# A change to a kernel

A Trainium2 kernel in Tile. Each change is traced through the code before it is run; then its result is given, and at the end why.

## The inputs

From the reference program:

~~~python
kernel_name = 'mk_seq_postln_d1_jaxref_r4_a7640d'
_drawn_inputs = setup_inputs
def setup_inputs(seed: int=0):
    np.random.seed(seed)
    _w = jnp.asarray
    def _L0_attn_setup():
        import jax, jax.numpy as jnp
        import numpy as np
        B, S, D, H = (2, 512, 512, 16)
        HD = D // H
        key = jax.random.key(seed)
        kx, kq, kk, kv, ko = jax.random.split(key, 5)
        scale = 1.0 / np.sqrt(D)
        return {'x': jax.random.normal(kx, (B, S, D), dtype=jnp.float32), 'wq': jax.random.normal(kq, (D, D), dtype=jnp.float32) * scale, 'wk': jax.random.normal(kk, (D, D), dtype=jnp.float32) * scale, 'wv': jax.random.normal(kv, (D, D), dtype=jnp.float32) * scale, 'wo': jax.random.normal(ko, (D, D), dtype=jnp.float32) * scale}
    _L0_attn_in = _L0_attn_setup()
    def _L0_ffn_setup():
        import jax, jax.numpy as jnp
        import numpy as np
        RANK = 64
        SCALING = 1.0 / RANK
        TEMPERATURE = 1.0
        key = jax.random.key(seed)
        k_x, k_a, k_b, k_w = jax.random.split(key, 4)
        B_, S, D = (4, 512, 512)
        E, R, O = (8, RANK, 512)
        x = jax.random.normal(k_x, (B_, S, D), dtype=jnp.float32)
        A = jax.random.normal(k_a, (E, R, D), dtype=jnp.float32) * (1.0 / np.sqrt(D))
        Bw = jax.random.normal(k_b, (E, O, R), dtype=jnp.float32) * 0.02
        Wr = jax.random.normal(k_w, (E, D), dtype=jnp.float32) * (1.0 / np.sqrt(D))
        br = jnp.zeros((E,), dtype=jnp.float32)
        return {'x': x, 'A': A, 'B': Bw, 'Wr': Wr, 'br': br}
    _L0_ffn_in = _L0_ffn_setup()
    _d = {'L0_attn_x': _L0_attn_in['x'], 'L0_attn_wq': _L0_attn_in['wq'], 'L0_attn_wk': _L0_attn_in['wk'], 'L0_attn_wv': _L0_attn_in['wv'], 'L0_attn_wo': _L0_attn_in['wo'], 'L0_ffn_A': _L0_ffn_in['A'], 'L0_ffn_B': _L0_ffn_in['B'], 'L0_ffn_Wr': _L0_ffn_in['Wr'], 'L0_ffn_br': _L0_ffn_in['br']}
    _x0 = _d['L0_attn_x']
    _d['L0_attn_x'] = jax.random.normal(jax.random.fold_in(jax.random.key(seed), 1), (4, 1024, 512), dtype=_x0.dtype)
    del _x0
    return _d
def setup_inputs(seed=0):
    import zlib
    import numpy as np
    out = dict(_drawn_inputs(seed))
    spreads = {'L0_ffn_br': (0.0, 0.8)}
    factors = {'L0_ffn_A': 8.0, 'L0_ffn_B': 8.0, 'L0_ffn_Wr': 8.0}
    for name, (base, spread) in spreads.items():
        noise = np.random.default_rng([zlib.crc32(name.encode()), seed]).standard_normal(out[name].shape)
        drawn = base * np.exp(spread * noise) if base else spread * noise
        out[name] = jnp.asarray(drawn.astype(out[name].dtype))
    for name, factor in factors.items():
        out[name] = (out[name] * factor).astype(out[name].dtype)
    return out
~~~

## The kernel

This version passes the check below.

~~~python
from contextlib import ExitStack
import concourse.bass as bass
import concourse.tile as tile
from concourse import mybir
from concourse.bass import ts
from concourse.masks import make_identity
from concourse._compat import with_exitstack
F32 = mybir.dt.float32
BF16 = mybir.dt.bfloat16
AF = mybir.ActivationFunctionType
ALU = mybir.AluOpType
AX = mybir.AxisListType
PSUM = bass.MemoryType.PSUM
P = 128
HD = 32
GH = P // HD
QC = 256
NP = 3
EPS = 1e-5
def keep_order(tc):
    last = {}
    for i in list(tc.nc.cur_bb.bb.instructions):
        if i.engine in last:
            tc.add_manual_dep(
                i,
                last[i.engine].name,
                mybir.DependencyInfo(mybir.DependencyClass.NoSync, mybir.DependencyReason.DATA),
                reason="program order",
            )
        last[i.engine] = i
@with_exitstack
def attention_then_experts(
    ctx: ExitStack,
    tc: tile.TileContext,
    x: bass.AP,
    xt: bass.AP,
    wq: bass.AP,
    wk: bass.AP,
    wv: bass.AP,
    wo: bass.AP,
    wa: bass.AP,
    wb: bass.AP,
    wr: bass.AP,
    br: bass.AP,
    out: bass.AP,
    rank: int,
):
    nc = tc.nc
    pe, act, dve, pool, sync = nc.tensor, nc.scalar, nc.vector, nc.gpsimd, nc.sync
    B, S, D = x.shape
    E = wr.shape[1]
    C = D // P
    NK = S // P
    NQ = S // QC
    TQ = QC // P
    NS = 2 * NK
    HT = NK // 2
    assert E * rank == D and P % rank == 0 and NS == NQ * NK // 2
    scaling = 1.0 / rank
    const = ctx.enter_context(tc.tile_pool(name="const", bufs=1))
    work = ctx.enter_context(tc.tile_pool(name="work", bufs=2))
    psum = ctx.enter_context(tc.tile_pool(name="psum", bufs=1, space=PSUM))
    banks = [psum.tile([P, 512], F32, tag=f"bank{i}", name=f"bank{i}") for i in range(8)]
    turn_of = [0]
    def bank():
        turn_of[0] += 1
        return banks[(turn_of[0] - 1) % len(banks)]
    def weight(name, src):
        w = const.tile([P, C, src.shape[1]], F32, tag=name, name=name)
        return w, lambda eng: eng.dma_start(w, src.rearrange("(c p) o -> p c o", p=P))
    def load_xt(b, n):
        t = work.tile([P, C, QC], F32, tag="xT", name="xT", bufs=3)
        sync.dma_start(t, xt[b].rearrange("(c p) s -> p c s", p=P)[:, :, ts(n, QC)])
        return t
    wq_sb, load_wq = weight("wq", wq)
    wk_sb, load_wk = weight("wk", wk)
    wv_sb, load_wv = weight("wv", wv)
    wo_sb, load_wo = weight("wo", wo)
    wr_sb, load_wr = weight("wr", wr)
    wa_sb, load_wa = weight("wa", wa)
    wb_sb, load_wb = weight("wb", wb)
    load_wq(sync)
    load_wk(act)
    ident = const.tile([P, P], F32, tag="ident", name="ident")
    make_identity(nc, ident)
    ident_b = const.tile([P, P], BF16, tag="ident_b", name="ident_b")
    pool.tensor_copy(ident_b, ident)
    ones_b = const.tile([P, P], BF16, tag="ones_b", name="ones_b")
    pool.memset(ones_b, 1.0)
    ones = const.tile([P, HD], F32, tag="ones", name="ones")
    pool.memset(ones, 1.0)
    power = const.tile([P, TQ], F32, tag="power", name="power")
    pool.memset(power, -0.5)
    rev = const.tile([P, TQ, E], F32, tag="rev", name="rev")
    for e in range(E):
        pool.memset(rev[:, :, e], float(E - e))
    expand_f = work.tile([NP * E, D], F32, tag="both", name="expand_f")
    pool.memset(expand_f, 0.0)
    for i in range(NP):
        pool.affine_select(
            out=expand_f.rearrange("p (e r) -> p e r", r=rank),
            in_=expand_f.rearrange("p (e r) -> p e r", r=rank),
            compare_op=ALU.not_equal,
            fill=1.0,
            base=-i * E,
            pattern=[[-1, E], [0, rank]],
            channel_multiplier=1,
        )
    expand = const.tile([NP * E, D], BF16, tag="expand", name="expand")
    pool.tensor_copy(expand, expand_f)
    spread_m = [const.tile([P, HT, GH, HD], BF16, tag=f"sm{i}", name=f"sm{i}") for i in range(2)]
    for t in spread_m:
        pool.memset(t, 0.0)
    load_wv(nc.gpsimd)
    load_wo(nc.gpsimd)
    load_wr(nc.gpsimd)
    load_wa(nc.gpsimd)
    load_wb(nc.gpsimd)
    br_sb = const.tile([P, E], F32, tag="br", name="br_sb")
    nc.gpsimd.dma_start(br_sb, br.to_broadcast((P, E)))
    def split(n, parts, name):
        pool.tensor_copy(parts[0], n)
        r = n
        for i in range(1, NP):
            rest = work.tile(list(n.shape), F32, tag=name, name=name, bufs=4)
            pool.tensor_tensor(rest, r, parts[i - 1], ALU.subtract)
            pool.tensor_copy(parts[i], rest)
            r = rest
    units = [(b, g) for b in range(B) for g in range(C)]
    qk, vS, mT, aT, top, probs, dens = {}, {}, {}, {}, {}, {}, {}
    def project_qk(u, n):
        b, g = units[u]
        s = {}
        def load():
            s["x"] = load_xt(b, n)
        def run():
            if n == 0:
                qk[u] = work.tile([P, 2, S], F32, tag="qk", name="qk", bufs=3)
            ps = bank()
            for i, w in enumerate((wq_sb, wk_sb)):
                for c in range(C):
                    pe.matmul(
                        ps[:, ts(i, QC)], w[:, c, ts(g, P)], s["x"][:, c, :], start=(c == 0), stop=(c == C - 1)
                    )
            act.copy(qk[u][:, :, ts(n, QC)], ps.rearrange("p (i q) -> p i q", q=QC))
        return load, run
    def project_v(b, n):
        s = {}
        def load():
            s["x"] = load_xt(b, n)
        def row(t):
            def f():
                if n == 0 and t == 0:
                    vS[b] = [work.tile([P, NK, D // 2], F32, tag="v", name="v", bufs=3) for _ in range(2)]
                ps = bank()
                for c in range(C):
                    pe.matmul(ps, s["x"][:, c, ts(t, P)], wv_sb[:, c, :], start=(c == 0), stop=(c == C - 1))
                for i in range(2):
                    act.copy(vS[b][i][:, n * TQ + t, :], ps[:, ts(i, D // 2)])
            return f
        return [(load if t == 0 else None, row(t)) for t in range(TQ)]
    def scores(u, s):
        t, n = divmod(s, 2)
        if s == 0:
            top[u] = work.tile([P, NK, GH, 2], F32, tag="top", name="top")
        tiles = [bank() for _ in range(GH)]
        for j, ps in enumerate(tiles):
            r = slice(j * HD, (j + 1) * HD)
            pe.matmul(ps, qk[u][r, 0, ts(t, P)], qk[u][r, 1, ts(n, 512)], start=True, stop=True)
        for j, ps in enumerate(tiles):
            dve.tensor_reduce(top[u][:, t, j, n : n + 1], ps, axis=AX.X, op=ALU.max, negate=True)
        if s % (NS // 2) == NS // 2 - 1:
            h = s // (NS // 2)
            m = work.tile([P, HT, GH], F32, tag="m", name="m")
            parts = [spread_m[h][:, :, :, i] for i in range(NP)]
            dve.tensor_reduce(m, top[u][:, ts(h, HT), :, :], axis=AX.X, op=ALU.min)
            split(m, parts, "mrest")
    def turn_m(u, h):
        ps = bank()
        for t in range(HT):
            pe.matmul(
                ps[:, ts(t, P)], spread_m[h][:, t, :, :].rearrange("p j i -> p (j i)"), ident_b, start=True, stop=True
            )
        mT[u, h] = work.tile([P, HT * P], BF16, tag="mT", name="mT", bufs=3)
        act.copy(mT[u, h], ps)
    def weigh(u, s):
        c, kp = divmod(s, NK // 2)
        h, off = divmod(c * QC, HT * P)
        tiles = [bank() for _ in range(GH)]
        rows = [slice(j * HD, (j + 1) * HD) for j in range(GH)]
        for j, ps in enumerate(tiles):
            r = slice(j * HD, j * HD + NP)
            pe.matmul(
                ps.rearrange("p (k q) -> p k q", q=QC),
                ones_b[r, :],
                mT[u, h][r, off : off + QC].unsqueeze(1).to_broadcast((NP, 2, QC)),
                start=True,
                stop=False,
            )
        for k in range(2):
            for r, ps in zip(rows, tiles):
                pe.matmul(
                    ps[:, ts(k, QC)],
                    qk[u][r, 1, ts(2 * kp + k, P)],
                    qk[u][r, 0, ts(c, QC)],
                    start=False,
                    stop=(k == 1),
                )
        pr = work.tile([P, 2, GH, QC], F32, tag="probs", name="probs", bufs=5)
        probs[u, c, kp] = pr
        for j, ps in enumerate(tiles):
            act.activation(pr[:, :, j, :], ps.rearrange("p (k q) -> p k q", q=QC), AF.Exp)
        if kp == 0:
            dens[u, c] = work.tile([P, GH * QC], F32, tag="dens", name="dens")
            pool.tensor_add(
                dens[u, c],
                pr[:, 0].rearrange("p j q -> p (j q)"),
                pr[:, 1].rearrange("p j q -> p (j q)"),
            )
        else:
            for k in range(2):
                pool.tensor_add(dens[u, c], dens[u, c], pr[:, k].rearrange("p j q -> p (j q)"))
    def combine(u, c):
        b, g = units[u]
        ps = bank()
        v = vS[b][g // 2]
        for k in range(NK):
            for j in range(GH):
                col = (g % 2) * P + j * HD
                pe.matmul(
                    ps[j * HD : (j + 1) * HD, 0:QC],
                    v[:, k, col : col + HD],
                    probs[u, c, k // 2][:, k % 2, j, :],
                    start=(k == 0),
                    stop=(k == NK - 1),
                )
        for j in range(GH):
            pe.matmul(
                ps[j * HD : (j + 1) * HD, QC : 2 * QC], ones, dens[u, c][:, ts(j, QC)], start=True, stop=True
            )
        both = work.tile([P, 2 * QC], F32, tag="both", name="both")
        act.copy(both, ps)
        dve.reciprocal(both[:, QC:], both[:, QC:])
        aT[b, g, c] = work.tile([P, QC], F32, tag="aT", name="aT", bufs=17)
        dve.tensor_mul(aT[b, g, c], both[:, :QC], both[:, QC:])
    def after(b, n, late=False):
        s = {"h": {}}
        every = (P, TQ, E)
        def load():
            for t in range(TQ):
                s["h"][t] = work.tile([P, D], F32, tag="h", name="h", bufs=6)
                sync.dma_start(s["h"][t], x[b, ts(n * TQ + t, P), :])
        def stats(t):
            if t == 0:
                s["mv"] = work.tile([P, TQ, 2], F32, tag="mv", name="mv")
            st = work.tile([P, 6], F32, tag="st", name="st")
            dve.bn_stats(st, s["h"][t])
            dve.bn_aggr(s["mv"][:, t, :], st)
            if t == TQ - 1:
                var = work.tile([P, TQ], F32, tag="var", name="var")
                pool.tensor_scalar_add(var, s["mv"][:, :, 1], EPS)
                s["rstd"] = work.tile([P, TQ], F32, tag="rstd", name="rstd")
                pool.tensor_tensor(s["rstd"], var, power, ALU.pow)
        def norm():
            for t in range(TQ):
                dve.tensor_scalar(
                    s["h"][t], s["h"][t], s["mv"][:, t, 0:1], s["rstd"][:, t : t + 1], ALU.subtract, ALU.mult
                )
        def project(t):
            def f():
                ps = bank()
                for c in range(C):
                    pe.matmul(ps, aT[b, c, n][:, ts(t, P)], wo_sb[:, c, :], start=(c == 0), stop=(c == C - 1))
                dve.tensor_add(s["h"][t], ps, s["h"][t])
                stats(t)
            return f
        def turn():
            if late:
                room = work.tile([P, 2, GH, QC], F32, tag="probs", name="room", bufs=5)
                s["hT"], s["u"] = room[:, 0], room[:, 1]
            else:
                s["hT"] = work.tile([P, C, QC], F32, tag="hT", name="hT", bufs=1)
            for t in range(TQ):
                ps = bank()
                for c in range(C):
                    pe.transpose(ps[:, ts(c, P)], s["h"][t][:, ts(c, P)], ident)
                act.copy(s["hT"][:, :, ts(t, P)], ps.rearrange("p (c q) -> p c q", q=P))
        def logits():
            ps = bank()[:, : TQ * E].rearrange("p (t e) -> p t e", e=E)
            for t in range(TQ):
                for c in range(C):
                    pe.matmul(
                        ps[:, t, :], s["hT"][:, c, ts(t, P)], wr_sb[:, c, :], start=(c == 0), stop=(c == C - 1)
                    )
            lg = s["lg"] = work.tile([P, TQ, E], F32, tag="lg", name="lg")
            dve.tensor_add(lg, ps, br_sb.unsqueeze(1).to_broadcast(every))
            best = work.tile([P, TQ], F32, tag="best", name="best")
            dve.tensor_reduce(best, lg, axis=AX.X, op=ALU.max)
            dve.tensor_sub(lg, lg, best.unsqueeze(2).to_broadcast(every))
            s["ex"] = work.tile([P, TQ, E], F32, tag="ex", name="ex")
            act.activation(s["ex"], lg, AF.Exp)
        def gate():
            lg = s["lg"]
            den = work.tile([P, TQ], F32, tag="den", name="den")
            dve.tensor_reduce(den, s["ex"], axis=AX.X, op=ALU.add)
            gt = work.tile([P, TQ], F32, tag="gate", name="gate")
            dve.reciprocal(gt, den)
            dve.tensor_scalar_mul(gt, gt, scaling)
            pick = work.tile([P, TQ, E], F32, tag="pick", name="pick")
            dve.tensor_scalar(pick, lg, 0.0, None, ALU.is_equal)
            dve.tensor_mul(pick, pick, rev)
            first = work.tile([P, TQ], F32, tag="first", name="first")
            dve.tensor_reduce(first, pick, axis=AX.X, op=ALU.max)
            dve.tensor_tensor(pick, pick, first.unsqueeze(2).to_broadcast(every), ALU.is_equal)
            dve.tensor_mul(pick, pick, gt.unsqueeze(2).to_broadcast(every))
            s["g3"] = work.tile([P, TQ, NP, E], BF16, tag="g3", name="g3")
            parts = [s["g3"][:, :, i, :] for i in range(NP)]
            split(pick, parts, "grest")
        def turn_gate():
            ps = bank()
            for t in range(TQ):
                pe.matmul(
                    ps[: NP * E, ts(t, P)],
                    s["g3"][:, t, :, :].rearrange("p i e -> p (i e)"),
                    ident_b,
                    start=True,
                    stop=True,
                )
            s["gT"] = work.tile([NP * E, QC], BF16, tag="gT", name="gT")
            act.copy(s["gT"], ps[: NP * E, :QC])
        def up(k2):
            def f():
                if k2 == 0 and not late:
                    s["u"] = work.tile([P, C, QC], F32, tag="u", name="u", bufs=1)
                u = s["u"][:, ts(k2, 2), :]
                pg, ps = bank(), bank()
                for i in range(2):
                    pe.matmul(pg[:, ts(i, QC)], expand[:, ts(2 * k2 + i, P)], s["gT"], start=True, stop=True)
                act.copy(u, pg.rearrange("p (i q) -> p i q", q=QC))
                for i in range(2):
                    for c in range(C):
                        pe.matmul(
                            ps[:, ts(i, QC)],
                            wa_sb[:, c, ts(2 * k2 + i, P)],
                            s["hT"][:, c, :],
                            start=(c == 0),
                            stop=(c == C - 1),
                        )
                dve.tensor_mul(u, ps.rearrange("p (i q) -> p i q", q=QC), u)
            return f
        def down(t):
            def f():
                ps = bank()
                for k in range(C):
                    pe.matmul(ps, s["u"][:, k, ts(t, P)], wb_sb[:, k, :], start=(k == 0), stop=(k == C - 1))
                dve.tensor_add(s["h"][t], ps, s["h"][t])
                stats(t)
            return f
        def store():
            norm()
            for t in range(TQ):
                sync.dma_start(out[b, ts(n * TQ + t, P), :], s["h"][t])
        first = [project(t) for t in range(TQ)]
        light = [norm, turn, logits, gate, turn_gate]
        second = [up(k) for k in range(C // 2)] + [down(t) for t in range(TQ)]
        return load, first, light, second, store
    steps = [(u, s) for u in range(-1, len(units)) for s in range(NS)]
    fill = {at: [] for at in range(len(steps) + NS)}
    small = {at: [] for at in range(len(steps) + 8 * NS)}
    early = {at: [] for at in range(len(steps) + NS)}
    def at(u, s):
        return (u + 1) * NS + s
    def put(where, load, run):
        fill[where].append(run)
        if load:
            early[max(where - 2, 0)].append(load)
    free = {u: [] for u in range(-1, len(units) + 1)}
    for u in range(-1, len(units)):
        slots = list(range(NS))
        if u >= 0:
            for c in range(NQ):
                where = at(u, (c + 1) * (NS // NQ))
                fill.setdefault(where, []).append(lambda u=u, c=c: combine(u, c))
            slots = [s for s in slots if s % (NS // NQ)]
        if u == -1:
            others = [p for n in range(NQ) for p in project_v(0, n)]
            others += [project_qk(1, n) for n in range(NQ)]
            for i, (load, run) in enumerate(others):
                put(at(-1, (i * NS) // len(others)), load, run)
            continue
        b, g = units[u]
        for n in range(NQ):
            if u + 2 < len(units):
                put(at(u, 4 * n + 1), *project_qk(u + 2, n))
        slots = [s for s in slots if s % 4 != 1]
        if g >= C // 2 and b + 1 < B:
            vs = [p for n in range(NQ) for p in project_v(b + 1, n)]
            mine = vs[(g - C // 2) * NK // 2 : (g - C // 2 + 1) * NK // 2]
            for i, p in enumerate(mine):
                put(at(u, 4 * i + 2), *p)
            slots = [s for s in slots if s % 4 != 2]
        free[u] = slots
    def pipeline(blocks):
        order = list(blocks[0][1])
        for i, blk in enumerate(blocks):
            if i + 1 < len(blocks):
                order += blocks[i + 1][1]
            order += blk[3]
        return order
    def place(blocks, places, delays):
        order = pipeline(blocks)
        seat = {}
        for where, run in zip(places, order):
            fill.setdefault(where, []).append(run)
            seat[id(run)] = where
        before = 0
        for load, first, light, second, store in blocks:
            early.setdefault(max(seat[id(first[0])] - 3, 0), []).append(load)
            w = max(seat[id(first[-1])], before) + 1
            before = seat[id(second[C // 2 - 1])]
            for i, f in enumerate(light):
                small.setdefault(w + delays[i], []).append(f)
            assert w + delays[-1] <= seat[id(second[0])], "too near"
            small.setdefault(seat[id(second[-1])] + 1, []).append(store)
    for b in range(1, B):
        places = [at(u, s) for u in range(b * C, (b + 1) * C) for s in free[u]]
        place([after(b - 1, n) for n in range(NQ)], places, (0, 1, 2, 3, 5))
    for n in range(NQ):
        load, run = project_qk(0, n)
        load()
        run()
    for i, (u, s) in enumerate(steps):
        for f in early.get(i, []):
            f()
        if u >= 0:
            weigh(u, s)
        if u + 1 < len(units):
            scores(u + 1, s)
        for h in range(2):
            if u + 1 < len(units) and s == h * (NS // 2) + NS // 2 - 1:
                small.setdefault(i + 3, []).insert(0, lambda u=u, h=h: turn_m(u + 1, h))
        for f in small.get(i, []):
            f()
        for f in fill.get(i, []):
            f()
    for f in small.get(len(steps), []) + fill.get(len(steps), []):
        f()
    blocks = [after(B - 1, n, late=True) for n in range(NQ)]
    order, loads = [], {0: [0, 1]}
    for n, part in ((0, 1), (1, 1), (2, 1), (0, 3), (1, 3), (3, 1), (2, 3), (3, 3)):
        if (n, part) in ((1, 1), (1, 3)):
            loads[len(order) + part // 2 * 2] = [n + 1 + part // 2]
        order += [(n, f) for f in blocks[n][part]]
    waiting = {}
    for i, (n, f) in enumerate(order):
        for k in loads.get(i, []):
            blocks[k][0]()
        if f is blocks[n][3][0]:
            for g in waiting.pop(n, []):
                g()
        f()
        for k in list(waiting):
            waiting[k].pop(0)()
            if not waiting[k]:
                del waiting[k]
        if f is blocks[n][1][-1]:
            waiting[n] = blocks[n][2][:-1] + [lambda: None, blocks[n][2][-1]]
        if f is blocks[n][3][-1]:
            waiting[n] = [blocks[n][4]]
    for g in sum(waiting.values(), []):
        g()
    keep_order(tc)
def kernel(
    L0_attn_x, L0_attn_wq, L0_attn_wk, L0_attn_wv, L0_attn_wo, L0_ffn_A, L0_ffn_B, L0_ffn_Wr, L0_ffn_br
):
    import numpy as np
    import concourse.bacc as bacc
    from concourse.bass_utils import run_bass_kernel_spmd
    x, A, Bw, br = (np.asarray(a) for a in (L0_attn_x, L0_ffn_A, L0_ffn_B, L0_ffn_br))
    E, R, D = A.shape
    layouts = {
        "x": x,
        "xt": x.transpose(0, 2, 1),
        "wq": np.asarray(L0_attn_wq).T,
        "wk": np.asarray(L0_attn_wk).T,
        "wv": np.asarray(L0_attn_wv).T,
        "wo": np.asarray(L0_attn_wo).T,
        "wa": A.reshape(E * R, D).T,
        "wb": Bw.transpose(0, 2, 1).reshape(E * R, -1),
        "wr": np.asarray(L0_ffn_Wr).T,
        "br": br.reshape(1, E),
    }
    nc = bacc.Bacc("TRN2", target_bir_lowering=False, num_devices=1)
    arrays, args = {}, []
    for name, a in layouts.items():
        a = np.ascontiguousarray(a)
        arrays[f"in_{name}"] = a
        args.append(nc.dram_tensor(f"in_{name}", a.shape, mybir.dt.from_np(a.dtype), kind="ExternalInput").ap())
    args.append(nc.dram_tensor("out_0", x.shape, F32, kind="ExternalOutput").ap())
    with tile.TileContext(nc) as tc:
        attention_then_experts(tc, *args, R)
    r = run_bass_kernel_spmd(nc, [arrays], core_ids=[0])
    return r.results[0]["out_0"]
~~~

## The check

Each version is built for the chip and then run in the instruction-level simulator with its race detector on. The run must end, and the outputs must be finite and agree with the reference within bounds. A version can fail by a data race, a semaphore race, a deadlock, NaN or inf, wrong values, a read of memory that it has not written, or a refusal by the build. The simulator fills memory that was never written with NaN and refuses most reads of bytes that still belong to an earlier tile. Tile gives a tile its slot at its first write; tiles of one tag take their slots in the order in which the code first writes them, while other ready work may be reordered; a deadlock over slots is found when the kernel is built.

## Change 1, to the kernel above

~~~diff
--- before.py
+++ after.py
@@ -54,11 +54,14 @@
     NQ = S // QC
     TQ = QC // P
     NS = 2 * NK
-    HT = NK // 2
-    assert E * rank == D and P % rank == 0 and NS == NQ * NK // 2
+    KH = S // 2
+    TH = NK // 2
+    KB = KH // HD
+    assert E * rank == D and P % rank == 0 and NS == 4 * TH
     scaling = 1.0 / rank
     const = ctx.enter_context(tc.tile_pool(name="const", bufs=1))
     work = ctx.enter_context(tc.tile_pool(name="work", bufs=2))
+    dram = ctx.enter_context(tc.tile_pool(name="dram", bufs=1, space=bass.MemoryType.DRAM))
     psum = ctx.enter_context(tc.tile_pool(name="psum", bufs=1, space=PSUM))
     banks = [psum.tile([P, 512], F32, tag=f"bank{i}", name=f"bank{i}") for i in range(8)]
     turn_of = [0]
@@ -85,16 +88,12 @@
     make_identity(nc, ident)
     ident_b = const.tile([P, P], BF16, tag="ident_b", name="ident_b")
     pool.tensor_copy(ident_b, ident)
-    ones_b = const.tile([P, P], BF16, tag="ones_b", name="ones_b")
-    pool.memset(ones_b, 1.0)
-    ones = const.tile([P, HD], F32, tag="ones", name="ones")
-    pool.memset(ones, 1.0)
     power = const.tile([P, TQ], F32, tag="power", name="power")
     pool.memset(power, -0.5)
     rev = const.tile([P, TQ, E], F32, tag="rev", name="rev")
     for e in range(E):
         pool.memset(rev[:, :, e], float(E - e))
-    expand_f = work.tile([NP * E, D], F32, tag="both", name="expand_f")
+    expand_f = work.tile([NP * E, D], F32, tag="o", name="expand_f", bufs=4)
     pool.memset(expand_f, 0.0)
     for i in range(NP):
         pool.affine_select(
@@ -108,9 +107,6 @@
         )
     expand = const.tile([NP * E, D], BF16, tag="expand", name="expand")
     pool.tensor_copy(expand, expand_f)
-    spread_m = [const.tile([P, HT, GH, HD], BF16, tag=f"sm{i}", name=f"sm{i}") for i in range(2)]
-    for t in spread_m:
-        pool.memset(t, 0.0)
     load_wv(nc.gpsimd)
     load_wo(nc.gpsimd)
     load_wr(nc.gpsimd)
@@ -127,7 +123,7 @@
             pool.tensor_copy(parts[i], rest)
             r = rest
     units = [(b, g) for b in range(B) for g in range(C)]
-    qk, vS, mT, aT, top, probs, dens = {}, {}, {}, {}, {}, {}, {}
+    qk, vS, vR, aT, top, den, raw, turned, outs, factor = {}, {}, {}, {}, {}, {}, {}, {}, {}, {}
     def project_qk(u, n):
         b, g = units[u]
         s = {}
@@ -135,7 +131,7 @@
             s["x"] = load_xt(b, n)
         def run():
             if n == 0:
-                qk[u] = work.tile([P, 2, S], F32, tag="qk", name="qk", bufs=3)
+                qk[u] = work.tile([P, 2, S], F32, tag="qk", name="qk", bufs=2)
             ps = bank()
             for i, w in enumerate((wq_sb, wk_sb)):
                 for c in range(C):
@@ -151,98 +147,105 @@
         def row(t):
             def f():
                 if n == 0 and t == 0:
-                    vS[b] = [work.tile([P, NK, D // 2], F32, tag="v", name="v", bufs=3) for _ in range(2)]
+                    vS[b] = dram.tile([C, HD, NK * GH, P], F32, tag=f"v{b}", name=f"v{b}")
                 ps = bank()
                 for c in range(C):
                     pe.matmul(ps, s["x"][:, c, ts(t, P)], wv_sb[:, c, :], start=(c == 0), stop=(c == C - 1))
-                for i in range(2):
-                    act.copy(vS[b][i][:, n * TQ + t, :], ps[:, ts(i, D // 2)])
+                rows = work.tile([P, D], F32, tag="v", name="v")
+                act.copy(rows, ps)
+                for r in range(GH):
+                    sync.dma_start(
+                        vS[b][:, :, (n * TQ + t) * GH + r, :].rearrange("g a c -> a g c"),
+                        rows[ts(r, HD), :].rearrange("a (g c) -> a g c", c=P),
+                    )
             return f
         return [(load if t == 0 else None, row(t)) for t in range(TQ)]
+    def load_v(u, n):
+        b, g = units[u]
+        vR[u, n] = work.tile([P, KB, P], F32, tag="vR", name="vR")
+        for i in range(P // HD):
+            sync.dma_start(vR[u, n][ts(i, HD)], vS[b][g, :, ts(n, KB), :])
     def scores(u, s):
-        t, n = divmod(s, 2)
+        n, t = divmod(s, NK)
         if s == 0:
-            top[u] = work.tile([P, NK, GH, 2], F32, tag="top", name="top")
+            top[u] = work.tile([P, 2, NK, GH], F32, tag="top", name="top")
+            den[u] = work.tile([P, 2, NK, GH], F32, tag="dens", name="dens")
         tiles = [bank() for _ in range(GH)]
         for j, ps in enumerate(tiles):
             r = slice(j * HD, (j + 1) * HD)
-            pe.matmul(ps, qk[u][r, 0, ts(t, P)], qk[u][r, 1, ts(n, 512)], start=True, stop=True)
+            pe.matmul(ps, qk[u][r, 0, ts(t, P)], qk[u][r, 1, ts(n, KH)], start=True, stop=True)
+        raw[u, s] = work.tile([P, GH, KH], F32, tag="raw", name="raw")
         for j, ps in enumerate(tiles):
-            dve.tensor_reduce(top[u][:, t, j, n : n + 1], ps, axis=AX.X, op=ALU.max, negate=True)
-        if s % (NS // 2) == NS // 2 - 1:
-            h = s // (NS // 2)
-            m = work.tile([P, HT, GH], F32, tag="m", name="m")
-            parts = [spread_m[h][:, :, :, i] for i in range(NP)]
-            dve.tensor_reduce(m, top[u][:, ts(h, HT), :, :], axis=AX.X, op=ALU.min)
-            split(m, parts, "mrest")
-    def turn_m(u, h):
-        ps = bank()
-        for t in range(HT):
-            pe.matmul(
-                ps[:, ts(t, P)], spread_m[h][:, t, :, :].rearrange("p j i -> p (j i)"), ident_b, start=True, stop=True
+            dve.tensor_reduce(top[u][:, n, t, j : j + 1], ps, axis=AX.X, op=ALU.max, negate=True)
+            act.activation(
+                raw[u, s][:, j, :],
+                ps,
+                AF.Exp,
+                bias=top[u][:, n, t, j : j + 1],
+                accum_out=den[u][:, n, t, j : j + 1],
             )
-        mT[u, h] = work.tile([P, HT * P], BF16, tag="mT", name="mT", bufs=3)
-        act.copy(mT[u, h], ps)
-    def weigh(u, s):
-        c, kp = divmod(s, NK // 2)
-        h, off = divmod(c * QC, HT * P)
-        tiles = [bank() for _ in range(GH)]
-        rows = [slice(j * HD, (j + 1) * HD) for j in range(GH)]
-        for j, ps in enumerate(tiles):
-            r = slice(j * HD, j * HD + NP)
-            pe.matmul(
-                ps.rearrange("p (k q) -> p k q", q=QC),
-                ones_b[r, :],
-                mT[u, h][r, off : off + QC].unsqueeze(1).to_broadcast((NP, 2, QC)),
-                start=True,
-                stop=False,
+    def turn_weights(u, s):
+        n, t = divmod(s, NK)
+        h, t = divmod(t, TH)
+        if t == 0:
+            turned[u, n, h] = [
+                work.tile([P, TH, GH, KH // 2], F32, tag=f"turned{i}", name=f"turned{i}", bufs=1) for i in range(2)
+            ]
+        for i in range(2):
+            dve.transpose(turned[u, n, h][i][:, t], raw[u, s][:, :, ts(i, KH // 2)])
+    def combine(u, n, h):
+        tiles = [bank() for _ in range(P // HD)]
+        for k in range(KB):
+            i, kb = divmod(k, KB // 2)
+            for j in range(GH):
+                for q, ps in enumerate(tiles):
+                    r = slice(q * HD, (q + 1) * HD)
+                    pe.matmul(
+                        ps[ts(j, HD), : TH * HD].rearrange("p (t q) -> p t q", q=HD),
+                        vR[u, n][r, k, ts(j, HD)],
+                        turned[u, n, h][i][r, :, j, ts(kb, HD)],
+                        start=(k == 0),
+                        stop=(k == KB - 1),
+                    )
+        o = work.tile([P, TH, P // HD, HD], F32, tag="o", name="o", bufs=4)
+        outs[u, n, h] = o
+        for q, ps in enumerate(tiles):
+            act.copy(o[:, :, q, :], ps[:, : TH * HD].rearrange("p (t q) -> p t q", q=HD))
+    def factors(u, h):
+        every = (P, 2, TH, GH)
+        nm, dn = top[u][:, :, ts(h, TH), :], den[u][:, :, ts(h, TH), :]
+        low = work.tile([P, TH, GH], F32, tag="low", name="low")
+        dve.tensor_reduce(low, nm.rearrange("p n t j -> p t j n"), axis=AX.X, op=ALU.min)
+        w = work.tile([P, 2, TH, GH], F32, tag="w", name="w")
+        pool.tensor_tensor(w, low.unsqueeze(1).to_broadcast(every), nm, ALU.subtract)
+        act.activation(w, w, AF.Exp)
+        wd = work.tile([P, 2, TH, GH], F32, tag="wd", name="wd")
+        pool.tensor_mul(wd, w, dn)
+        total = work.tile([P, TH, GH], F32, tag="total", name="total")
+        pool.tensor_add(total, wd[:, 0], wd[:, 1])
+        dve.reciprocal(total, total)
+        f = work.tile([P, 2, TH, GH, HD], F32, tag="f", name="f", bufs=1)
+        for n in range(2):
+            pool.tensor_tensor(
+                f[:, n],
+                w[:, n].unsqueeze(3).to_broadcast((P, TH, GH, HD)),
+                total.unsqueeze(3).to_broadcast((P, TH, GH, HD)),
+                ALU.mult,
             )
-        for k in range(2):
-            for r, ps in zip(rows, tiles):
-                pe.matmul(
-                    ps[:, ts(k, QC)],
-                    qk[u][r, 1, ts(2 * kp + k, P)],
-                    qk[u][r, 0, ts(c, QC)],
-                    start=False,
-                    stop=(k == 1),
-                )
-        pr = work.tile([P, 2, GH, QC], F32, tag="probs", name="probs", bufs=5)
-        probs[u, c, kp] = pr
-        for j, ps in enumerate(tiles):
-            act.activation(pr[:, :, j, :], ps.rearrange("p (k q) -> p k q", q=QC), AF.Exp)
-        if kp == 0:
-            dens[u, c] = work.tile([P, GH * QC], F32, tag="dens", name="dens")
-            pool.tensor_add(
-                dens[u, c],
-                pr[:, 0].rearrange("p j q -> p (j q)"),
-                pr[:, 1].rearrange("p j q -> p (j q)"),
-            )
-        else:
-            for k in range(2):
-                pool.tensor_add(dens[u, c], dens[u, c], pr[:, k].rearrange("p j q -> p (j q)"))
-    def combine(u, c):
+        factor[u, h] = f
+    def turn_factors(u, h):
         b, g = units[u]
-        ps = bank()
-        v = vS[b][g // 2]
-        for k in range(NK):
-            for j in range(GH):
-                col = (g % 2) * P + j * HD
-                pe.matmul(
-                    ps[j * HD : (j + 1) * HD, 0:QC],
-                    v[:, k, col : col + HD],
-                    probs[u, c, k // 2][:, k % 2, j, :],
-                    start=(k == 0),
-                    stop=(k == NK - 1),
-                )
-        for j in range(GH):
-            pe.matmul(
-                ps[j * HD : (j + 1) * HD, QC : 2 * QC], ones, dens[u, c][:, ts(j, QC)], start=True, stop=True
-            )
-        both = work.tile([P, 2 * QC], F32, tag="both", name="both")
-        act.copy(both, ps)
-        dve.reciprocal(both[:, QC:], both[:, QC:])
-        aT[b, g, c] = work.tile([P, QC], F32, tag="aT", name="aT", bufs=17)
-        dve.tensor_mul(aT[b, g, c], both[:, :QC], both[:, QC:])
+        t = work.tile([P, 2, TH * P], F32, tag="ft", name="ft", bufs=1)
+        for n in range(2):
+            ps = bank()
+            for i in range(TH):
+                pe.transpose(ps[:, ts(i, P)], factor[u, h][:, n, i].rearrange("p j d -> p (j d)"), ident)
+            act.copy(t[:, n], ps)
+        o = [outs[u, n, h].rearrange("p t q d -> p (t q d)") for n in range(2)]
+        for n in range(2):
+            pool.tensor_mul(o[n], o[n], t[:, n])
+        aT[b, g, h] = work.tile([P, TH * P], F32, tag="aT", name="aT", bufs=9)
+        pool.tensor_add(aT[b, g, h], o[0], o[1])
     def after(b, n, late=False):
         s = {"h": {}}
         every = (P, TQ, E)
@@ -263,20 +266,23 @@
                 pool.tensor_tensor(s["rstd"], var, power, ALU.pow)
         def norm():
             for t in range(TQ):
-                dve.tensor_scalar(
+                pool.tensor_scalar(
                     s["h"][t], s["h"][t], s["mv"][:, t, 0:1], s["rstd"][:, t : t + 1], ALU.subtract, ALU.mult
                 )
         def project(t):
             def f():
                 ps = bank()
                 for c in range(C):
-                    pe.matmul(ps, aT[b, c, n][:, ts(t, P)], wo_sb[:, c, :], start=(c == 0), stop=(c == C - 1))
+                    pe.matmul(
+                        ps, aT[b, c, n // 2][:, ts(n % 2 * TQ + t, P)], wo_sb[:, c, :], start=(c == 0), stop=(c == C - 1)
+                    )
                 dve.tensor_add(s["h"][t], ps, s["h"][t])
                 stats(t)
             return f
         def turn():
             if late:
-                room = work.tile([P, 2, GH, QC], F32, tag="probs", name="room", bufs=5)
+                tag = ("raw", "turned0", "raw", "turned1")[n]
+                room = work.tile([P, 2, C, QC], F32, tag=tag, name="room", bufs=2 if tag == "raw" else 1)
                 s["hT"], s["u"] = room[:, 0], room[:, 1]
             else:
                 s["hT"] = work.tile([P, C, QC], F32, tag="hT", name="hT", bufs=1)
@@ -364,42 +370,37 @@
         light = [norm, turn, logits, gate, turn_gate]
         second = [up(k) for k in range(C // 2)] + [down(t) for t in range(TQ)]
         return load, first, light, second, store
-    steps = [(u, s) for u in range(-1, len(units)) for s in range(NS)]
-    fill = {at: [] for at in range(len(steps) + NS)}
-    small = {at: [] for at in range(len(steps) + 8 * NS)}
-    early = {at: [] for at in range(len(steps) + NS)}
-    def at(u, s):
-        return (u + 1) * NS + s
+    steps = [(u, s) for u in range(len(units)) for s in range(NS)]
+    N = len(steps)
+    fill = {i: [] for i in range(N + NS)}
+    small = {i: [] for i in range(N + 8 * NS)}
+    early = {i: [] for i in range(N + NS)}
     def put(where, load, run):
         fill[where].append(run)
         if load:
             early[max(where - 2, 0)].append(load)
-    free = {u: [] for u in range(-1, len(units) + 1)}
-    for u in range(-1, len(units)):
-        slots = list(range(NS))
-        if u >= 0:
-            for c in range(NQ):
-                where = at(u, (c + 1) * (NS // NQ))
-                fill.setdefault(where, []).append(lambda u=u, c=c: combine(u, c))
-            slots = [s for s in slots if s % (NS // NQ)]
-        if u == -1:
-            others = [p for n in range(NQ) for p in project_v(0, n)]
-            others += [project_qk(1, n) for n in range(NQ)]
-            for i, (load, run) in enumerate(others):
-                put(at(-1, (i * NS) // len(others)), load, run)
-            continue
-        b, g = units[u]
-        for n in range(NQ):
-            if u + 2 < len(units):
-                put(at(u, 4 * n + 1), *project_qk(u + 2, n))
-        slots = [s for s in slots if s % 4 != 1]
+    free = {}
+    for u, (b, g) in enumerate(units):
+        first = u * NS
+        for k in range(4):
+            n, h = divmod(k, 2)
+            fill[first + 4 * k + 5].append(lambda u=u, n=n, h=h: combine(u, n, h))
+        for n in range(2):
+            early[first + 4 * n + (1 if u else 3)].append(lambda u=u, n=n: load_v(u, n))
+        for h in range(2):
+            small[first + 4 * h + 12].append(lambda u=u, h=h: factors(u, h))
+            small[first + 4 * h + 14].append(lambda u=u, h=h: turn_factors(u, h))
+        if u + 1 < len(units):
+            for n in range(NQ):
+                put(first + 4 * n + 3, *project_qk(u + 1, n))
+        free[u] = [first + s for s in range(NS) if s % 2 == 0]
         if g >= C // 2 and b + 1 < B:
             vs = [p for n in range(NQ) for p in project_v(b + 1, n)]
-            mine = vs[(g - C // 2) * NK // 2 : (g - C // 2 + 1) * NK // 2]
-            for i, p in enumerate(mine):
-                put(at(u, 4 * i + 2), *p)
-            slots = [s for s in slots if s % 4 != 2]
-        free[u] = slots
+            for i, p in enumerate(vs[(g - C // 2) * NK // 2 : (g - C // 2 + 1) * NK // 2]):
+                put(first + 4 * i + 2, *p)
+            free[u] = [i for i in free[u] if i % 4 == 0]
+    for i, p in enumerate(p for n in range(NQ) for p in project_v(0, n)):
+        put(i // 2, *p)
     def pipeline(blocks):
         order = list(blocks[0][1])
         for i, blk in enumerate(blocks):
@@ -423,28 +424,21 @@
             assert w + delays[-1] <= seat[id(second[0])], "too near"
             small.setdefault(seat[id(second[-1])] + 1, []).append(store)
     for b in range(1, B):
-        places = [at(u, s) for u in range(b * C, (b + 1) * C) for s in free[u]]
+        places = [i for u in range(b * C, (b + 1) * C) for i in free[u]]
         place([after(b - 1, n) for n in range(NQ)], places, (0, 1, 2, 3, 5))
     for n in range(NQ):
         load, run = project_qk(0, n)
         load()
         run()
-    for i, (u, s) in enumerate(steps):
+    for i in range(N + 3):
         for f in early.get(i, []):
             f()
-        if u >= 0:
-            weigh(u, s)
-        if u + 1 < len(units):
-            scores(u + 1, s)
-        for h in range(2):
-            if u + 1 < len(units) and s == h * (NS // 2) + NS // 2 - 1:
-                small.setdefault(i + 3, []).insert(0, lambda u=u, h=h: turn_m(u + 1, h))
-        for f in small.get(i, []):
+        if i < N:
+            scores(*steps[i])
+        if 0 < i <= N:
+            turn_weights(*steps[i - 1])
+        for f in small.get(i, []) + fill.get(i, []):
             f()
-        for f in fill.get(i, []):
-            f()
-    for f in small.get(len(steps), []) + fill.get(len(steps), []):
-        f()
     blocks = [after(B - 1, n, late=True) for n in range(NQ)]
     order, loads = [], {0: [0, 1]}
     for n, part in ((0, 1), (1, 1), (2, 1), (0, 3), (1, 3), (3, 1), (2, 3), (3, 3)):
~~~

### Trace

1. Hunks in order.
- Constants: KH=512, TH=4, KB=16, NS=16; a DRAM pool is added.
- `ones_b`, `ones`, `spread_m` go; `expand_f` moves to tag "o", 4 slots.
- `qk` bufs 3 to 2. V goes to DRAM tiles `v{b}` and returns through `load_v` into tag "vR".
- `scores` now does Exp with a per-half maximum into tag "raw" and sums into "dens".
- `turn_weights`: DVE 32x32 transposes into `turned0/1`, bufs=1.
- `combine`: row and column tiles, four banks, output to tag "o".
- `factors`, `turn_factors`: tags low, w, wd, total, f, ft; aT has 9 slots.
- `norm` moves to Pool; late rooms use raw/turned tags; the schedule is rewritten.

2. Space, bytes per partition.
- const: wq, wk, wv, wo, wa, wb at 8192 each = 49152. wr is 4*8*4=128, ident 512, ident_b 256, expand 1024, power 8, rev 64, br 32. With padding the total is about 51300.
- work: xT 3*4096=12288; qk 2*8192=16384; v 2*2048=4096; vR 2*16*128*4=16384; raw 2*8192=16384; turned 2*(4*4*256*4=16384)=32768; o 4*2048=8192; f 2*4*4*32*4=4096; ft 4096; aT 9*1024=9216; h 6*2048=12288; hT 4096; u 4096; top and dens 2*128 each; the small ones come to about 3 KB.
- These work tags sum to 144384, plus about 3.5 KB. The total is near 199200 bytes against about 208 KiB, so it fits by about 13 KB.

3. Late rooms. Shape [P,2,C,QC] F32 is 2*4*256*4=8192 bytes. raw is 8192 and turned is 16384, so the tag maximum holds. `room[:,0]` is [P,C,QC], matching hT and u.

4. V layout. `rows[ts(r,32),:]` viewed "a (g c) -> a g c" is [32,4,128]. The destination `vS[b][:, :, (n*2+t)*4+r, :]` is [C,HD,P], rearranged to a g c = [32,4,128]. Key = T*128 + r*32 + a, so block T*4+r is key//32. `load_v` reads `vS[b][g,:,ts(n,16),:]` = [32,16,128] into 32 partitions, four times. `vR[u,n][ts(i,HD)]` is [32,16,128], so shapes agree. Each run of 128 floats is 512 B.

5. V ordering: is everything written before `load_v`? For b=0, p index i goes to slot i//2, so 16 rows occupy slots 0..7. `load_v(0,0)` sits at early[3] and needs key blocks 0..15, which are rows T=0..3. Rows i=0,1 fill slot 0 and i=2,3 fill slot 1, so all are traced before 3. `load_v(0,1)` at early[7] needs T=4..7 (i=4..7, slots 2,3), also traced. T=0..3 is keys 0..511. The row loads: put(where=i//2) places the load at max(i//2-2,0), so n=0,1,2 all load at 0, n=3 at 1.
Does NQ*TQ give NK rows? 4*2=8 rows, so i runs to 7 and slots run 0..3. Rows T=4..7 fill slots 2 and 3, before 7.
For b+1, vs has 8 entries: g=2 takes 0..3 and g=3 takes 4..7, at first+2,6,10,14. Unit (b+1,0) loads at first+1 and first+5, later than 14 of the previous unit. DRAM dependency is tracked on the pool tile, as Tile tracks accesses by tile.

6. xT slots, 3. Prologue: four project_qk(0,n), each load then run. At early[0]: loads for V n=0,1,2 (i=0,2,4 at where 0,1,2), then project_qk(1,0) at where 3 loads at 1, and V n=3 (i=6, where 3) loads at 1. List order at early[1]: project_qk(1,0) is put in the units loop before the V loop, so qk load first, then V n=3.
Allocation order: V0,V1,V2,Q0,V3. Consumers: slot 0 fill rows 0,1 (V0); slot 1 rows V1; slot 2 V2; slot 3: qk run put first, then V3. Q0 takes V0's slot, whose readers were traced at step 0. V3 takes V1's slot, whose readers are traced at step 1, after early[1]. The load of V3 waits on PE work that precedes in the PE queue nothing needing V3. On the sync queue, what follows V3's load? `rows` DMAs of V1 come after it: these do not gate V1's matmuls unless "v" slots (2) block.
V1 row(0) copies to rows slot 0, whose previous user is V0 row 0, with DMAs traced at step 0 and ahead in the queue. V1 row(1) likewise reuses slot 1 of V0 row 1. Its bank reuse needs only the DVE reduces and ACT Exps of step 0. So V1 matmuls finish without sync items behind V3's load. No cycle.

7. Does a read released by tile handle work when the load precedes the earlier tile's last reader in code? keep_order adds program-order edges: V3's DMA at sync is traced before V1's matmuls on PE, but these are different engines, so the edge set is acyclic by step 6. In steady state, unit u puts qk at 4n+3 (load 4n+1) and V at 4i+2 for each row (load at 4i for even i). At g=2: V loads at 0 and 8; qk loads at 1,5,9,13. V x loaded at 0 is used at 2 and 6. Order V(0),Q(1),Q(5),V(8),Q(9),Q(13). Q(5) takes a third slot; V(8) takes Q(1)'s, used 3; Q(9) takes V(0)'s, last used 6. It closes.

8. qk with 2 slots. qk[u+1] is first written at first+3 (n=0), needing qk[u-1] done; its last reader is scores(u-1,15). Fine. scores(u+1,0) comes at first+16, with n=3 written at first+15. For s=0 keys 0..511 and query tile 0 suffice.

9. raw, 2 slots. raw[s] is written at step s; turn_weights(s-1) runs the same step after it. raw[s+1] needs the readers of raw[s-1], traced in step s. DVE order in step s: reduces of s, then transposes of s-1. No wait on a later item: ACT Exp(s) needs raw[s-2] transposes, traced in step s-1.

10. turned, 1 slot each. Group k is written at steps 4k+1..4k+4, and combine at fill[4k+5]. Group k+1's first transpose is also in step 4k+5, traced before that step's fill.
The write at turn_weights(u, 4k+4) in step 4k+5 would claim the slot of group k, whose readers, `combine(k)`, are traced afterwards in the same step. Question: does DVE waiting for combine block combine? combine(k) on PE needs: turned group k (DVE done), vR, four banks.
PE before it: scores of step 4k+5 took four banks, and those of step 4k+4 four more. combine's banks are reused after ACT and DVE reads traced before the waiting transposes. The oldest bank combine takes was last read in step 4k+4 or earlier. A `logits` call can also sit in step 4k+5: its bank is freed by a DVE add queued behind the waiting transpose, but combine takes the next four of eight, not that one. The transposes therefore wait only on PE work that can proceed.

11. Group order: s maps to n=s//8, h=(s%8)//4, so k=2n+h, matching `divmod(k, 2)`. The last is group 3 of unit 15: transposes end at i=N, combine at N+1, turn_factors at N+2, and `range(N + 3)` reaches it.

12. Transpose algebra. With 32x32 blocks, turned[32q+kk, t, j, 32kb+qq] = raw[32q+qq, j, 256i+32kb+kk]. combine contracts kk in row group q with vR block k=8i+kb, replicated in every quadrant. Output partitions are 32j+dim and columns (t,qq), and o places them at query t*128+q*32+qq. The mapping is consistent.

13. PSUM in combine: row tile q writes only bank q, and head j only quadrant j. `start` clears bank x quadrant j, so the interleaved groups do not disturb each other. Different row tiles never share a bank at the same time, as the Trainium skill's PSUM page requires. The 128 columns copied are all written.

14. Softmax: top holds -max per half, low = -global max, w = exp(low - nm) = exp(max_n - max) <= 1. total is at least about 1, and factor = w/total. The Trainium skill describes the accumulator as the row sum of results, so den is sound.

15. vR, 2 slots. load_v(u,0) at first+1 needs combine(u-1,0,1), at first-7. load_v(u,1) at first+5 needs combine(u-1,1,1), at first+1. Tag o, 4 slots: unit u+1's combines at 21 and 25 replace o(0,0) and o(1,0), both read at 14. f and ft: read at 14, rewritten at 16 and 18.

16. aT, 9 slots. The tenth tile (step 18) replaces (g0,h0), last read at step 6. The eleventh, in small[30], replaces another h0 tile, also last read at step 6, while (g0,h1), whose last reader is project(1) of block 3 in fill[30], traced later, stays held. Is there a cycle? The Pool add's slot was last read by PE at step 6, traced earlier. The wait resolves.

17. place, 24 seats: block 0 has w=3 and 8<=8; block 1 has w=11 and 16<=20; block 2 has w=23 and 28<=32; block 3 has w=37 and 42<=48. For b=3, block 3 has w=35 and 40<=40. hT turns at 12, 24, 38 follow ups at 10, 22, 36. h load at 25 follows store at 15. At a batch boundary the load at 61 reuses block 1's slots, stored at 27.

18. Operands: Pool touches only SBUF in norm, factors and turn_factors. DVE transpose works on 32-multiples, SBUF to SBUF. Whether the builder takes a three-dimensional fp32 pattern there is not settled by the printed lines; flattened, every 32-column block is contiguous.

19. Weighing: no certain fault appears. The riskiest access is the single-slot `turned` rewrite traced before its reader; the line that closes it is `fill[first + 4 * k + 5].append(...)` with combine's four free banks. The DRAM round trip is closed by rows being traced before `load_v` on a tracked tile. The forecast is a pass, with residual risk in the transpose's pattern and the slot waits.

Verdict before the run: it passes the check (chance of passing: 77 in 100).

### Result

The version passed the check. It also gave the right result on a Trainium2 chip.

## Why change 1 passed

A near version was refused by the build:

~~~text
AssertionError: tensor_tensor on nc.gpsimd: min with in0 dt.float32, in1 dt.float32 and out dt.float32 has no Pool-engine datapath: with a floating-point out the Pool engine runs only pow, or add, subtract and mult on floating-point inputs (neuron-cc: NCC_IBIR766 "the Pool engine only supports pow/add/subtract/mult for float TensorTensor", or NCC_IXCG966 / NCC_IXCG083 when in0 is a 32- or 64-bit integer); use nc.vector.tensor_tensor
  line 495, in kernel: attention_then_experts(tc, *args, R)
  line 441, in attention_then_experts: f()
  line 391, in <lambda>: small[first + 4 * h + 12].append(lambda u=u, h=h: factors(u, h))
[cut]
~~~

From that version to this one:

~~~diff
--- before.py
+++ after.py
@@ -216,5 +216,5 @@
         nm, dn = top[u][:, :, ts(h, TH), :], den[u][:, :, ts(h, TH), :]
         low = work.tile([P, TH, GH], F32, tag="low", name="low")
-        pool.tensor_tensor(low, nm[:, 0], nm[:, 1], ALU.min)
+        dve.tensor_reduce(low, nm.rearrange("p n t j -> p t j n"), axis=AX.X, op=ALU.min)
         w = work.tile([P, 2, TH, GH], F32, tag="w", name="w")
         pool.tensor_tensor(w, low.unsqueeze(1).to_broadcast(every), nm, ALU.subtract)
@@ -387,5 +387,5 @@
             fill[first + 4 * k + 5].append(lambda u=u, n=n, h=h: combine(u, n, h))
         for n in range(2):
-            early[first + 4 * n + 1].append(lambda u=u, n=n: load_v(u, n))
+            early[first + 4 * n + (1 if u else 3)].append(lambda u=u, n=n: load_v(u, n))
         for h in range(2):
             small[first + 4 * h + 12].append(lambda u=u, h=h: factors(u, h))
~~~

The easiest break was in `factors`, which needs the smaller of two float32 negated maxima. The near version wrote `pool.tensor_tensor(low, nm[:, 0], nm[:, 1], ALU.min)`. The build refused it because, with a float output, the Pool engine runs only pow, or add, subtract and mult on float inputs. That rule comes from the message. This version uses `dve.tensor_reduce(low, nm.rearrange("p n t j -> p t j n"), axis=AX.X, op=ALU.min)`, which takes the same minimum over n on the Vector engine. The float `tensor_tensor` work left on Pool in `factors` and `turn_factors` is subtract, multiply and add. The older `rstd` uses pow.

The second changed line guards the V round trip. Rows T=2 and T=3 of batch 0 are written in `fill[1]`. With `early[first + 4 * n + 1]`, `load_v(0, 0)` would be traced at step 1 before them, although it reads key blocks 0..15, that is rows T=0..3. It would therefore read unwritten DRAM. This is not run, since the build stopped first. `(1 if u else 3)` moves the load to step 3, after `fill[1]`. `load_v(0, 1)` was safe either way, because T=4..7 are written in `fill[2]` and `fill[3]`, before step 5.

The trace in hindsight. The forecast was right. Step 5 decided the DRAM order; no step tested Pool's arithmetic operations, and step 18 said only "Pool touches only SBUF".
False: step 2, "aT 9*1024=9216": each is 4*128*4=2048 bytes, so 18432. "top and dens 2*128 each": 2*256 each. Large work tags are 153600, not "144384"; with constants and about 3.8 KB of small tiles the total is near 208600, not "199200", leaving about 4.4 KB before padding, not "13 KB".
Step 5, "16 rows occupy slots 0..7": 8 rows, slots 0..3, corrected there.
The pass settles the space and step 18's open doubt about the transpose pattern, which rested on builder behaviour.

To carry over. When elementwise work moves to Pool, check each operation with its dtypes against what the Pool engine executes, as well as the memory it touches. When data goes through DRAM, check in the first unit that every row is written before its reload is traced.
